# A change to a kernel

A Trainium2 kernel in raw Bass. Each change is traced through the code before it is run; then its result is given, and at the end why.

## The inputs

The reference program's inputs, by name, type and shape:

~~~text
x: float32 [4, 512, 256]
ctx_1024: float32 [4, 64, 256]
L0_attn_q_weight: float32 [256, 16, 16]
L0_attn_v_weight: float32 [256, 16, 16]
L0_attn_out_w: float32 [256, 256]
L0_attn_out_b: float32 [256]
L0_xattn_Wq: float32 [256, 1024]
L0_xattn_bq: float32 [1024]
L0_xattn_Wk: float32 [256, 1024]
L0_xattn_bk: float32 [1024]
L0_xattn_Wv: float32 [256, 1024]
L0_xattn_bv: float32 [1024]
L0_xattn_Wo: float32 [1024, 256]
L0_xattn_bo: float32 [256]
L0_ffn_Ws: float32 [256, 8]
L0_ffn_bs: float32 [8]
L0_ffn_W1: float32 [8, 256, 1024]
L0_ffn_b1: float32 [8, 1024]
L0_ffn_W2: float32 [8, 1024, 256]
L0_ffn_b2: float32 [8, 256]
~~~

## The kernel

This version passes the check below. Parts that the changes do not touch are left out, as marked.

~~~python
def build_program(nc, A, out):
    import concourse.bass as bass
    from concourse import mybir
    from concourse.alu_op_type import AluOpType as ALU
    from contextlib import ExitStack
    import numpy as np
    F32, F32R, BF16 = mybir.dt.float32, mybir.dt.float32r, mybir.dt.bfloat16
    I32, U32 = mybir.dt.int32, mybir.dt.uint32
    ACT = mybir.ActivationFunctionType
    AX = mybir.AxisListType
    P = 128
    T, B, D = A["x"].shape
    ROWS = T * B
    NT = ROWS // P
    NJ = B // P
    MC = D // P
    HS = A["L0_attn_q_weight"].shape[1]
    HD = D // HS
    CB, CK, _ = A["ctx_1024"].shape
# ... lines 20 to 23 left out
    E = A["L0_ffn_Ws"].shape[1]
    CAP = ROWS // E
    F = A["L0_ffn_W1"].shape[2]
    FC = F // P
    NH = CAP // P
# ... lines 29 to 31 left out
    SEARCHES = NBITS // 2
# ... lines 33 to 35 left out
    NV = 5
# ... lines 37 to 46 left out
    class At:
# ... lines 48 to 52 left out
        def within(self, count):
            return not isinstance(self.n, int) or 0 <= self.n < count
        @property
        def slot(self):
# ... lines 57 to 63 left out
    def wait(eng, sem, value):
        if isinstance(value, int) and value <= 0:
            return
        eng.wait_ge(sem, value)
    class Order:
        def __init__(self, eng, sem):
            self.eng, self.sem, self.base, self.k = eng, sem, 0, 0
        def __call__(self, ins):
            self.k += 1
            ins.then_inc(self.sem, 1)
            self.eng.wait_ge(self.sem, self.base + self.k)
# ... lines 75 to 81 left out
    with ctx:
        sem = lambda name: ctx.enter_context(nc.semaphore(name))
        def region(tensors, stack=None):
            got = [(stack or ctx).enter_context(nc.sbuf_tensor(n, s, d)) for n, s, d in tensors]
            return got if len(got) > 1 else got[0]
# ... lines 87 to 97 left out
        blk_ones, blk_tri = region([("blk_ones", [P, P], BF16), ("blk_tri", [P, P], BF16)])
        one_col = region([("one_col", [P, 2], F32)])
        neg_half = region([("neg_half", [P, NT], F32)])
        eps_col, warm = region([("eps_col", [P, 1], F32), ("warm", [P, 1], F32)])
        bias_cols, b1_cols = region([("bias_cols", [P, 3 * NC], F32), ("b1_cols", [P, E * FC], F32)])
        bo_bc, ws_sb, bs_bc = region([("bo_bc", [P, D], F32), ("ws_sb", [P, MC, E], F32), ("bs_bc", [P, E], F32)])
        stats, mv, rstd = region([("stats", [P, NT, 6], F32), ("mv", [P, NT, 2], F32), ("rstd", [P, NT], F32)])
        nmean = region([("nmean", [P, NT], F32)])
        stats3, mv3, rstd3 = region([("stats3", [P, 2, 6], F32), ("mv3", [P, 2, 2], F32), ("rstd3", [P, 2], F32)])
        mx, sums, rsum = region([("mx", [P, 2, HX], F32), ("sums", [P, 2, HX], F32), ("rsum", [P, 2, HX], F32)])
        gates, idx = region([("gates", [P, E, NH], F32), ("idx", [P, E, NH], U32)])
# ... lines 109 to 116 stand in the diff
        nmean3, neg_one = region([("nmean3", [P, 2], F32), ("neg_one", [P, 1], F32)])
        kT = region([("kT", [P, 2, CB * CK], F32)])
        (X,), (onehot, iota_rep, xg) = overlay(
            [("X", [P, NT, D], F32)],
            [("onehot", [P, 2, P, NT], BF16), ("iota_rep", [P, P, NT], BF16), ("xg", [P, 2, NH, D], F32)])
        (V_T,), (h_hi, h_lo) = overlay(
            [("V_T", [P, NC, CB, CK], F32)],
            [("h_hi", [P, FC, CAP], F32R), ("h_lo", [P, FC, CAP], F32R)])
# ... lines 125 to 143 left out
        (WqT, mixT, _, ctxT, Wv, Wo), late, ffn = overlay(
            [("WqT", [P, NC, D], F32), ("mixT", [P, MC, T, P], F32), ("room", [P, 2 * D], F32),
             ("ctxT", [P, MC, CB * CK], F32), ("Wv", [P, MC, HK], F32),
             ("Wo", [P, NC, D], F32)],
            [("prob", [P, 2, HX, CK], F32), ("xn2", [P, 2, D], F32), ("xT_hi", [P, 2, MC, P], F32R),
             ("xT_lo", [P, 2, MC, P], F32R), ("xn3", [P, 2, D], F32),
             ("PT_hi", [P, 2, NC, P], F32R), ("PT_lo", [P, 2, NC, P], F32R)],
# ... lines 151 to 164 stand in the diff
        banks += [q_banks[:, 2 * m:2 * m + 2].rearrange("p a n -> p (a n)") for m in range(2)]
        banks += [bank(i) for i in range(4, 8)]
        ex = banks[7][:, 0:(NP + 1) * HS].rearrange("p (a h) -> p a h", h=HS)
        den = banks[7][:, 128:128 + T * HS].rearrange("p (a h) -> p a h", h=HS)
        rden = banks[7][:, 256:256 + T * HS].rearrange("p (a h) -> p a h", h=HS)
        ld_x = [sem(f"ld_x{j}") for j in range(NJ)]
        ld = {n: sem(f"ld_{n}") for n in ("cols", "ctx", "wqa", "attw", "outb", "small", "wq", "wk", "wv")}
        xn3_stored = sem("xn3_stored")
        x2_stored = sem("x2_stored")
        ident_ready, mask_ready, consts_ready, ones_ready = (
            sem(n) for n in ("ident_ready", "mask_ready", "consts_ready", "ones_ready"))
        pool_order, dve_order = sem("pool_order"), sem("dve_order")
        full = [sem(f"full{b}") for b in range(8)]
        cols_ready, ctxT_ready, owT_ready, MT_ready, Nw_ready = (
            sem(n) for n in ("cols_ready", "ctxT_ready", "owT_ready", "MT_ready", "Nw_ready"))
        WqT_ready, bq_placed, kv_ready = (
            sem(n) for n in ("WqT_ready", "bq_placed", "kv_ready"))
        G_hi_ready, G_ready = (sem(n) for n in ("G_hi_ready", "G_ready"))
        V_ready = sem("V_ready")
        H_hi_ready, H_ready = sem("H_hi_ready"), sem("H_ready")
        var1_ready, rstd1_ready, xn1_ready, xnT_ready, q_ready = (
            sem(n) for n in ("var1_ready", "rstd1_ready", "xn1_ready", "xnT_ready", "q_ready"))
        dif_ready, sq_ready, dist_ready, ex_ready, weighted, summed, scaled, mixed, mixT_ready = (
            sem(n) for n in ("dif_ready", "sq_ready", "dist_ready", "ex_ready", "weighted", "summed", "scaled",
                             "mixed", "mixT_ready"))
        xb_ready, x1_ready, var2_ready, rstd2_ready = (
            sem(n) for n in ("xb_ready", "x1_ready", "var2_ready", "rstd2_ready"))
# ... lines 192 to 201 left out
        def block_turns(what, j):
            bank, by = {"T": (0, xnT_ready), "M": (0, mixT_ready), "q": (2, dif_ready), "y": (0, x1_ready)}[what]
# ... lines 204 to 244 left out
        v3 = lambda ap, a: ap.rearrange("p (a n) -> p a n", a=a)
        raw = lambda ap: ap.bitcast(F32)
# ... lines 247 to 253 left out
        def sp_part1(sp):
            def load_x(j):
                sp.dma_start(X[:, j::NJ, :], x_rows[:, j::NJ, :]).then_inc(ld_x[j], 16)
            load_x(0)
            sp.dma_start(wqa[:], wq_s).then_inc(ld["wqa"], 16)
            sp.dma_start(ctx_sb[:], ctx_rows).then_inc(ld["ctx"], 16)
            sp.dma_start(owa[:], ow_s).then_inc(ld["attw"], 16)
            sp.dma_start(wva[:], wv_s).then_inc(ld["attw"], 16)
            load_x(1)
            load_x(2)
            sp.dma_start(Wq[:], chunked(A["L0_xattn_Wq"])).then_inc(ld["wq"], 16)
            load_x(3)
            sp.dma_start(Wk[:], chunked(A["L0_xattn_Wk"])).then_inc(ld["wk"], 16)
            sp.dma_start(Wv[:], chunked(A["L0_xattn_Wv"])).then_inc(ld["wv"], 16)
            sp.dma_start(Wo[:], chunked(A["L0_xattn_Wo"])).then_inc(xn3_stored, 16)
# ... lines 269 to 284 left out
        def pool_more_tables(pool, order):
# ... lines 286 to 296 left out
            for r in range(SEARCHES):
                ins = g.memset(trials_f[:, r, 1:2], float(4 ** (SEARCHES - 1 - r)))
# ... lines 299 to 308 left out
            g.tensor_scalar(blk_half[:], blk_ones[:], 0.5, None, ALU.mult).then_inc(consts_ready, 1)
        def pool_part1(pool, order):
            g = nc.gpsimd
            def inverse_std(tiles, var_ready, n, done):
# ... lines 313 to 317 left out
                g.tensor_scalar(nmean[:, tiles], nmean[:, tiles], -1.0, None, ALU.mult).then_inc(done, 1)
# ... lines 319 to 325 left out
            for s in range(NJ):
                if s >= 1:
                    pool.wait_ge(scaled, s)
                    g.tensor_tensor(acc[:], acc[:], q[:, (s - 1) % 2], ALU.add).then_inc(mixed, 1)
                pool.wait_ge(xn1_ready, T * (s + 1))
                g.tensor_tensor(X[:, s::NJ, :], X[:, s::NJ, :],
                                outb_bc[:].unsqueeze(1).to_broadcast([P, T, D]), ALU.add).then_inc(xb_ready, 1)
# ... lines 333 to 346 left out
        def act_part1(act):
# ... lines 348 to 356 left out
            def xnT_evac(j):
                for m in range(MC):
                    ps = bank_full(act, f"T{j}{m}")
                    a.activation(xnT[:, m], v3(ps[:], T), ACT.Copy).then_inc(xnT_ready, 1)
            def q_evac(j, *halves):
                if j >= 2:
                    act.wait_ge(mixed, j - 1)
                for m in halves or range(2):
                    ps = bank_full(act, f"q{j}{m}")
                    a.activation(q[:, j % 2, 2 * m:2 * m + 2], v3(ps[:], 2), ACT.Copy).then_inc(q_ready, 1)
# ... lines 367 to 392 left out
            def G_evac(c):
                for h in range(2):
                    ps = bank_full(act, f"G{c}{h}")
                    a.activation(of_head(G_hi, c, h), by_chunk(ps), ACT.Copy, scale=DK ** -0.5).then_inc(G_hi_ready, 1)
# ... lines 397 to 408 left out
            a.activation(ctxT[:], v3(ps[:], MC), ACT.Copy).then_inc(ctxT_ready, 1)
            ps = bank_full(act, "owT")
            a.activation(owT[:], v3(ps[:], MC), ACT.Copy).then_inc(owT_ready, 1)
# ... lines 412 to 415 left out
            a.activation(bias_cols[:], ps[:, 0:3 * NC], ACT.Copy).then_inc(cols_ready, 1)
# ... lines 417 to 449 left out
        def dve_part1(dve, order):
            v = nc.vector
            def statistics(j, var_ready):
                for t in range(T):
                    ins = v.bn_stats(stats[:, t * NJ + j, :], X[:, t * NJ + j, :])
                order(ins)
                for t in range(T):
                    ins = v.bn_aggr(mv[:, t * NJ + j, :], stats[:, t * NJ + j, :])
# ... lines 458 to 465 left out
            def WqT_evac(k):
                ps = v3(bank_full(dve, f"WqT{k}")[:], 2)
                for c in range(2):
                    ins = v.tensor_scalar(WqT[:, 2 * k + c, 0:D - 1], ps[:, c, 0:D - 1], ps[:, c, D - 1:D], None,
# ... lines 470 to 480 left out
            def scale(j):
                dve.wait_ge(summed, j + 1)
                v.tensor_tensor(by_head(acc[:]), by_head(acc[:]),
                                rden.rearrange("p a h -> p (a h)").unsqueeze(2).to_broadcast([P, T * HS, HD]),
                                ALU.mult).then_inc(scaled, 1)
            by_head = lambda ap: ap.rearrange("p a (h d) -> p (a h) d", d=HD)
            def differences(s):
# ... lines 488 to 493 left out
                v.tensor_tensor(w[:, 5:6], q_banks[:, 2:3], Q[:, 1:2], ALU.subtract).then_inc(dif_ready, 1)
            def distances(s):
# ... lines 496 to 498 left out
                v.tensor_reduce(dist[:].rearrange("p a h -> p (a h)"),
                                sq[:].rearrange("p a (h d) -> p (a h) d", d=HD), AX.X, ALU.add).then_inc(dist_ready, 1)
            def weigh(s):
                dve.wait_ge(ex_ready, s + 1)
                for t, first, step in ((0, 0, 1), (1, 4, 1), (2, 1, 2), (3, 2, 1)):
                    ins = v.tensor_reduce(den[:, t], ex[:, first:first + 2 * step + 1:step].rearrange("p a h -> p h a"),
# ... lines 505 to 510 left out
                v.tensor_tensor(by_head(w), by_head(w),
                                ex[:, 0:NP].rearrange("p a h -> p (a h)").unsqueeze(2).to_broadcast([P, NP * HS, HD]),
                                ALU.mult).then_inc(weighted, 1)
            for j in range(NJ):
                dve.wait_ge(ld_x[j], 16)
                statistics(j, var1_ready)
                if j == 1:
                    dve.wait_ge(mask_ready, 1)
                    ps = bank_full(dve, "MT")
                    v.tensor_tensor(MTs[:], v3(ps[:, 0:MC * P], MC), mask16[:].unsqueeze(1).to_broadcast([P, MC, P]),
                                    ALU.mult).then_inc(MT_ready, 1)
# ... lines 522 to 552 left out
            v.tensor_tensor(acc[:], acc[:], q[:, s % 2], ALU.add).then_inc(mixed, 1)
# ... lines 554 to 562 left out
            v.memset(masks[:, 1:2], (1 << LOW_BITS) - 1).then_inc(ones_ready, 1)
# ... lines 564 to 685 left out
        LEAD_T, LEAD, LAG = 3, 2, 1
        steps = lambda a, b: [At(0, k, NJ) for k in range(a, b)]
        DONE = LAG + 1
# ... lines 689 to 698 left out
        def pe_H(pe):
            t = nc.tensor
            def H_chunk(c):
                if c == 0:
                    pe.wait_ge(xn3_stored, 16)
# ... lines 704 to 712 left out
        def act_H(act):
            a = nc.scalar
            def H_chunk(c):
                for m in range(2):
                    ps = bank_full(act, f"H{c}{m}")
                    a.activation(H_hi[:, 2 * m:2 * m + 2, c], v3(ps[:], 2), ACT.Copy).then_inc(H_hi_ready, 1)
            return H_chunk
        def dve_H(dve):
            def H_chunk(c):
                for m in range(2):
                    ps = bank_full(dve, f"H{c}{m}")
                    dve.wait_ge(H_hi_ready, 2 * c + m + 1)
                    nc.vector.tensor_tensor(H_lo[:, 2 * m:2 * m + 2, c], v3(ps[:], 2), raw(H_hi[:, 2 * m:2 * m + 2, c]),
                                            ALU.subtract).then_inc(H_ready, 1)
            return H_chunk
        xn2_ready, T_full, xT_hi_ready, xT_ready = (sem(n) for n in ("xn2_ready", "T_full", "xT_hi_ready", "xT_ready"))
        scores_full, max_ready, shifted, exp_ready, rsum_ready, prob_ready = (
            sem(n) for n in ("scores_full", "max_ready", "shifted", "exp_ready", "rsum_ready", "prob_ready"))
        PT_full, PT_hi_ready, PT_ready = sem("PT_full"), sem("PT_hi_ready"), sem("PT_ready")
# ... lines 732 to 737 stand in the diff
            t.matmul(out_ps, hi, rhs_lo, start=False, stop=False)
            return t.matmul(out_ps, lo, rhs_hi, start=False, stop=last_one)
        def pe_step(pe, k):
            t = nc.tensor
            nxt, new, cur, done = k + LEAD_T, k + LEAD, k, k + (-DONE)
# ... lines 743 to 745 left out
            if cur.within(NT):
                s, n = cur.slot, cur.n
                pe.wait_ge(prob_ready, n + 1)
                wait(pe, PT_ready, 2 * n)
# ... lines 750 to 757 left out
            if nxt.within(NT):
                s, n = nxt.slot, nxt.n
                pe.wait_ge(xn2_ready, n + 1)
                wait(pe, xT_ready, n)
                for m in range(MC):
# ... lines 763 to 769 stand in the diff
                    mm = t.transpose(banks[6][:, D + m * P:D + (m + 1) * P], xn3[:, s, m * P:(m + 1) * P], ident[:])
            mm.then_inc(T_full, 1)
            if new.within(NT):
                s, n, b = new.slot, new.n, new.group
                pe.wait_ge(xT_ready, n + 1)
                wait(pe, shifted, n - 1)
                if n < 2:
                    pe.wait_ge(H_ready, max(H_last[2 * s:2 * s + 2]))
                for g in range(2):
                    cols = slice(g * 512, (g + 1) * 512)
# ... lines 780 to 783 left out
            if cur.within(NT):
                s, n, b = cur.slot, cur.n, cur.group
                wait(pe, x2_ready, n)
# ... lines 787 to 805 left out
        def act_step(act, k, H_chunk):
            a = nc.scalar
            ahead, nxt, new, cur, old, done = k + LEAD_T + 1, k + LEAD_T, k + LEAD, k, k + (-LAG), k + (-DONE)
            if cur.within(NT):
                s, n = cur.slot, cur.n
                for g in range(2):
                    act.wait_ge(PT_full, 2 * n + g + 1)
                    a.activation(PT_hi[:, s, 4 * g:4 * g + 4], v3(banks[4 + g][:], 4), ACT.Copy).then_inc(PT_hi_ready, 1)
            if done.within(NT):
                s, n = done.slot, done.n
                act.wait_ge(T_full, n + DONE + LEAD_T + 1)
                a.activation(xn3T[:, s], v3(banks[6][:, D:2 * D], MC), ACT.Copy).then_inc(xn3T_ready, 1)
            if nxt.within(NT):
                s, n = nxt.slot, nxt.n
                act.wait_ge(T_full, n + 1)
                wait(act, scores_full, n - 1)
                a.activation(xT_hi[:, s], v3(banks[6][:, 0:D], MC), ACT.Copy).then_inc(xT_hi_ready, 1)
            if ahead.within(NT) and ahead.n >= len(H_STEPS):
                s, n = ahead.slot, ahead.n
                act.wait_ge(T_full, n - 1)
                a.activation(xn2[:, s, 0:D - 1], X[:, n, 0:D - 1], ACT.Identity, bias=nmean[:, n:n + 1],
# ... lines 827 to 833 stand in the diff
                a.activation(xn3[:, s], X[:, n, :], ACT.Identity, bias=nmean3[:, s:s + 1],
                             scale=rstd3[:, s:s + 1]).then_inc(xn3_ready, 1)
            if new.within(NT):
                s, n = new.slot, new.n
                if k in H_STEPS and k.n in H_BEFORE_EXP:
                    H_chunk(H_BEFORE_EXP[k.n])
                act.wait_ge(shifted, n + 1)
                a.activation(prob[:, s], prob[:, s], ACT.Exp).then_inc(exp_ready, 1)
        def pool_step(pool, k, order):
            g = nc.gpsimd
            nxt, old, normed = k + LEAD_T, k + (-LAG), k + 1
            if old.within(NT):
# ... lines 846 to 855 stand in the diff
                g.tensor_tensor(prob[:, s], prob[:, s], rsum[:, s].unsqueeze(2).to_broadcast([P, HX, CK]),
                                ALU.mult).then_inc(prob_ready, 1)
            if nxt.within(NT):
                n = nxt.n
                pool.wait_ge(xn2_ready, n + 1)
                g.tensor_tensor(X[:, n, :], X[:, n, :], bo_bc[:], ALU.add).then_inc(x1b_ready, 1)
# ... lines 862 to 864 left out
        W1_loaded, W2_loaded = ([sem(f"{w}_loaded{p}") for p in range(PLACES)] for w in ("W1", "W2"))
        W1_hi_ready, W2_hi_ready, W1_ready, W2_ready, W1_late, W2_late = (
            sem(n) for n in ("W1_hi_ready", "W2_hi_ready", "W1_ready", "W2_ready", "W1_late", "W2_late"))
# ... lines 868 to 879 left out
        def W_high(act, nth):
            e, j, part = half(nth)
            p = e % PLACES
            if j < 2:
                act.wait_ge(scores_full, NJ * (e + 1))
                act.wait_ge(W1_loaded[p], 16)
                nc.scalar.activation(W1_hi[:, part, p], W1_raw[:, part, p], ACT.Copy).then_inc(W1_hi_ready, 1)
            else:
                act.wait_ge(out_full, NJ * (e + 1))
                act.wait_ge(W2_loaded[p], 16)
                nc.scalar.activation(W2_hi[:, p, part], W2_raw[:, p, part], ACT.Copy).then_inc(W2_hi_ready, 1)
        def W_low(pool, nth):
            e, j, part = half(nth)
# ... lines 893 to 897 left out
            nc.gpsimd.tensor_tensor(lo[at], W[at], raw(hi[at]), ALU.subtract).then_inc(ready, 1)
        def dve_step(dve, k, order):
            v = nc.vector
            nxt, new, cur, old, normed = k + LEAD_T, k + LEAD, k, k + (-LAG), k + 1
            if old.within(NT):
# ... lines 903 to 905 left out
                v.tensor_tensor(X[:, n, :], banks[7][:, 0:D], X[:, n, :], ALU.add).then_inc(x2_ready, 1)
                dve.wait_ge(x2_ready, n + 1)
            def PT_low():
                for g in range(2):
                    dve.wait_ge(PT_hi_ready, 2 * cur.n + g + 1)
                    c = slice(4 * g, 4 * g + 4)
                    v.tensor_tensor(PT_lo[:, cur.slot, c], v3(banks[4 + g][:], 4), raw(PT_hi[:, cur.slot, c]),
                                    ALU.subtract).then_inc(PT_ready, 1)
            if not new.within(NT):
# ... lines 915 to 920 stand in the diff
                    dve.wait_ge(exp_ready, normed.n + 1)
                    order(v.tensor_reduce(sums[:, normed.slot], prob[:, normed.slot], AX.X, ALU.add))
                    v.reciprocal(rsum[:, normed.slot], sums[:, normed.slot]).then_inc(rsum_ready, 1)
            else:
                if normed.within(NT):
                    dve.wait_ge(exp_ready, normed.n + 1)
                    last = v.tensor_reduce(sums[:, normed.slot], prob[:, normed.slot], AX.X, ALU.add)
                if old.within(NT):
                    last = v.bn_stats(stats3[:, s], X[:, n, :])
                if old.within(NT) or normed.within(NT):
                    order(last)
                if normed.within(NT):
                    v.reciprocal(rsum[:, normed.slot], sums[:, normed.slot]).then_inc(rsum_ready, 1)
                if old.within(NT):
                    v.bn_aggr(mv3[:, s], stats3[:, s]).then_inc(var3_ready, 1)
                if cur.within(NT):
                    PT_low()
            if nxt.within(NT):
                s, n = nxt.slot, nxt.n
                dve.wait_ge(xT_hi_ready, n + 1)
                v.tensor_tensor(xT_lo[:, s], v3(banks[6][:, 0:D], MC), raw(xT_hi[:, s]), ALU.subtract).then_inc(xT_ready, 1)
            if new.within(NT):
                s, n = new.slot, new.n
                dve.wait_ge(scores_full, n + 1)
                wait(dve, PT_full, 2 * (n - 1))
                for g in range(2):
                    hs = slice(8 * g, 8 * g + 8)
                    ps = v3(sc(s)[g][:], 8)
                    v.tensor_reduce(mx[:, s, hs], ps, AX.X, ALU.max).then_inc(max_ready, 1)
                for g in range(2):
                    hs = slice(8 * g, 8 * g + 8)
                    ps = v3(sc(s)[g][:], 8)
                    dve.wait_ge(max_ready, 2 * n + g + 1)
                    ins = v.tensor_tensor(prob[:, s, hs], ps, mx[:, s, hs].unsqueeze(2).to_broadcast([P, 8, CK]),
                                          ALU.subtract)
# ... lines 956 to 962 stand in the diff
                    sp.wait_ge(x2_ready, n + 1)
                    sp.dma_start(out_rows[:, n - NJ + 1:n + 1, :], X[:, n - NJ + 1:n + 1, :]).then_inc(x2_stored, 16)
                    sp.wait_ge(out_full, n + 1)
                    load_W2(sp, n // NJ)
                if n % NJ == 1:
                    sp.wait_ge(scores_full, NJ * (n // NJ + 1))
                    load_W1(sp, n // NJ)
# ... lines 970 to 973 left out
        def act_part2(act):
            H_of = act_H(act)
            def H_chunk(c):
                for nth, chunks in enumerate(H_BEFORE_ACT):
                    if c == chunks[0]:
                        act.wait_ge(rstd2_ready, nth + 1)
                        wait(act, T_full, nth - 1)
# ... lines 981 to 991 left out
        tried_ready, signs_ready = sem("tried_ready"), sem("signs_ready")
        shifted3, exp3_ready, probs_ready, keysT_full, count_full, count_ready = (
            sem(n) for n in ("shifted3", "exp3_ready", "probs_ready", "keysT_full", "count_full",
                             "count_ready"))
        ranks_ready, offsets_full, pos_ready, posT_full, vals_split = (
            sem(n) for n in ("ranks_ready", "offsets_full", "pos_ready", "posT_full", "vals_split"))
        iota_ready = sem("iota_ready")
        flat3 = lambda ap: ap.rearrange("p a b -> p (a b)")
# ... lines 1000 to 1009 left out
        def dve_part3(dve, order):
            v = nc.vector
            dve.wait_ge(logits_full, DONE)
            order(v.tensor_tensor(logits[:], v3(banks[7][:, D:D + NT * E], NT),
                                  bs_bc[:].unsqueeze(1).to_broadcast([P, NT, E]), ALU.add))
            order(v.tensor_reduce(rowmax[:], logits[:], AX.X, ALU.max))
            v.tensor_tensor(logits[:], logits[:], rowmax[:].unsqueeze(2).to_broadcast([P, NT, E]),
                            ALU.subtract).then_inc(shifted3, 1)
            dve.wait_ge(exp3_ready, 1)
            order(v.tensor_reduce(rowmax[:], logits[:], AX.X, ALU.add))
# ... lines 1020 to 1029 stand in the diff
            dve.wait_ge(tried_ready, 1)
            tried, searched = trials_f[:, 0], high[:]
            for r in range(SEARCHES):
                for b in range(1, 3):
                    ins = v.tensor_scalar(flags_all[:, b - 1], searched, tried[:, b:b + 1], None, ALU.is_ge, ALU.add,
                                          accum_out=cnt[:, b - 1:b])
                ins.then_inc(count_ready, 1)
                new = r + 1 in (HIGH_ROUNDS, SEARCHES)
                if r == 0:
                    v.tensor_tensor(bits[:, 1], patterns, masks[:, 1:2].to_broadcast([P, P]), ALU.bitwise_and)
# ... lines 1040 to 1049 left out
                if not new:
                    v.scalar_tensor_tensor(out=trial[:], in0=steps_f[:, r], scalar=reached[:], in1=known,
                                           op0=ALU.mult, op1=ALU.add).then_inc(tried_ready, 1)
                    dve.wait_ge(tried_ready, r + 2)
                    tried = trial
                else:
                    order(v.scalar_tensor_tensor(out=thr[:], in0=step, scalar=reached[:], in1=tried[:, 0:1],
                                                 op0=ALU.mult, op1=ALU.add))
                if r + 1 == HIGH_ROUNDS:
                    v.scalar_tensor_tensor(out=keys[:], in0=high[:], scalar=thr[:], in1=low[:],
                                           op0=ALU.subtract, op1=ALU.add).then_inc(tried_ready, 1)
                    dve.wait_ge(tried_ready, r + 2)
# ... lines 1062 to 1091 stand in the diff
            v.tensor_scalar(halves[0][:, a:b], second[:, a:b], 0.5, None, ALU.is_lt)
            order(v.tensor_scalar(halves[1][:, a:b], second[:, a:b], 0.5, None, ALU.is_ge))
            for h in range(NH):
                v.tensor_tensor(vals_h[:, a:b, :, h], vals[:, a:b],
                                halves[h][:, a:b].unsqueeze(3).to_broadcast([P, b - a, NT, NV]), ALU.mult)
        def act_part3(act):
            act.wait_ge(shifted3, 1)
            nc.scalar.activation(logits[:], logits[:], ACT.Exp).then_inc(exp3_ready, 1)
# ... lines 1100 to 1111 left out
        def pool_part3(pool, order):
# ... lines 1113 to 1125 left out
            order(g.tensor_tensor(rest[:], rest[:], vals[:, :, :, 3], ALU.subtract))
            g.tensor_copy(vals[:, :, :, 4], rest[:]).then_inc(vals_split, 1)
        def pe_part3(pe):
            t = nc.tensor
            pe.wait_ge(probs_ready, 1)
            t.transpose(banks[0][:, 0:P], flat3(probs[:]), ident[:]).then_inc(keysT_full, 1)
            for r in range(SEARCHES):
                pe.wait_ge(count_ready, r + 1)
                t.matmul(banks[1][:, 0:3], blk_ones[:], cnt[:], start=True, stop=False)
# ... lines 1135 to 1153 stand in the diff
            sp.wait_ge(logits_full, DONE)
            sp.wait_ge(xn3_stored, 16 * NT + 16)
            sp.dma_start(b2_bc[:], row_broadcast(A["L0_ffn_b2"].rearrange("e d -> (e d)"), E * D)
                         .rearrange("p (e d) -> p e d", e=E)).then_inc(b2_loaded, 16)
            for e in range(PLACES, E):
                sp.wait_ge(up_full, (FC // 2) * (e - PLACES + 1))
                load_W1(sp, e)
                sp.wait_ge(down_full, NH * (e - PLACES + 1))
                load_W2(sp, e)
# ... lines 1163 to 1180 stand in the diff
            for x in FIRST_LISTS[:-1]:
                list_of(x)
            transposes(EXPERTS[0])
            list_of(FIRST_LISTS[-1])
            for k in EXPERTS:
# ... lines 1186 to 1192 stand in the diff
                        bank = banks[f // 2]
                        if f % 2 == 0:
                            wait(pe, h_ready, (FC // 2) * (e - 1) + f // 2 + 1)
# ... lines 1196 to 1201 stand in the diff
                            mm.then_inc(up_full, 1)
                if nxt.within(E):
                    transposes(nxt)
                for h in range(NH):
                    if cur.within(E):
                        e, s = cur.n, cur.slot
                        if h == 0:
                            wait_W2(pe, e)
                        wait(pe, y_ready, NH * (e - 1) + h + 1)
                        for f in range(FC):
                            if h == 0 and f % 2 == 0:
                                pe.wait_ge(h_ready, (FC // 2) * e + f // 2 + 1)
                            hs = slice(h * P, (h + 1) * P)
                            mm = product3(banks[6 + h][:, 0:D], h_hi[:, f, hs], h_lo[:, f, hs], W2_hi[:, p, f], W2_lo[:, p, f],
                                          f == 0, f == FC - 1)
                            if ahead.within(E) and h == NH - 1 and f == FC // 2 - 1:
                                list_of(ahead)
                        mm.then_inc(down_full, 1)
        def act_part4(act):
            a = nc.scalar
            def xgT_high(x):
# ... lines 1223 to 1229 stand in the diff
                if cur.within(E):
                    e = cur.n
                    for g in range(FC // 2):
                        n = (FC // 2) * e + g
                        act.wait_ge(up_full, n + 1)
                        wait(act, h_ready, n - 1)
                        for f in (2 * g, 2 * g + 1):
                            ins = a.activation(hbuf[:, g % 2, f % 2], banks[g][:, (f % 2) * CAP:(f % 2 + 1) * CAP],
                                               ACT.Gelu_apprx_tanh, bias=b1_cols[:, e * FC + f:e * FC + f + 1])
                        ins.then_inc(gelu_ready, 1)
                if nxt.within(E):
                    xgT_high(nxt)
                if cur.within(E) and PLACES <= (k + 3).n < E:
# ... lines 1243 to 1245 left out
                    for m in range(MC):
                        a.activation(W1_hi[:, m, p], W1_raw[:, m, p], ACT.Copy).then_inc(W1_hi_ready, 1)
                    act.wait_ge(W2_loaded[p], 32)
                    for part in (slice(0, FC // 2), slice(FC // 2, FC)):
                        a.activation(W2_hi[:, p, part], W2_raw[:, p, part], ACT.Copy).then_inc(W2_hi_ready, 1)
        def pool_part4(pool, order):
            g = nc.gpsimd
            def gather(x):
                e, s = x.n, x.slot
                pool.wait_ge(idx_ready, e + 1)
                wait(pool, xgT_full, e - 1)
# ... lines 1257 to 1263 stand in the diff
            for k in EXPERTS:
                nxt2, cur = k + 2, k
                if nxt2.within(E):
                    gather(nxt2)
                if cur.within(E):
# ... lines 1269 to 1271 left out
                    for h in range(NH):
                        pool.wait_ge(y_ready, NH * e + h + 1)
                        if h == 0:
                            wait(pool, added, 16 * NH * e)
                        g.indirect_dma_start(out_flat, bass.IndirectOffsetOnAxis(ap=idx[:, e, h:h + 1], axis=0),
                                             ybuf[:, h], None, bounds_check=ROWS - 1, oob_is_err=True,
                                             compute_op=ALU.add).then_inc(added, 16)
            pool.wait_ge(added, 16 * NH * E)
        def dve_part4(dve, order):
            v = nc.vector
            dve.wait_ge(iota_ready, 1)
            def outputs(e):
                dve.wait_ge(b2_loaded, 16)
                wait(dve, added, 16 * NH * e)
                for h in range(NH):
                    ins = v.tensor_scalar(ybuf[:, h], b2_bc[:, e], gates[:, e, h:h + 1], None, ALU.mult)
                ins.then_inc(yb_ready, 1)
                dve.wait_ge(yb_ready, e + 1)
                for h in range(NH):
                    dve.wait_ge(down_full, NH * e + h + 1)
                    v.scalar_tensor_tensor(out=ybuf[:, h], in0=banks[6 + h][:, 0:D], scalar=gates[:, e, h:h + 1],
                                           in1=ybuf[:, h], op0=ALU.mult, op1=ALU.add).then_inc(y_ready, 1)
            LOW_AT = [[(1, 3)], [(2, 3)], [(1, 4), (2, 4)], [(1, 5)], [(2, 5), (1, 6)], [(2, 6), (1, 7)], [(2, 7)], []]
            def W_low_late(layer, e):
                p = e % PLACES
                W, hi, lo, hi_ready, late = ((W1_raw, W1_hi, W1_lo, W1_hi_ready, W1_late) if layer == 1 else
                                             (W2_raw, W2_hi, W2_lo, W2_hi_ready, W2_late))
                dve.wait_ge(hi_ready, 2 * (e + 1))
                at = (slice(None), slice(None), p) if layer == 1 else (slice(None), p)
# ... lines 1301 to 1308 stand in the diff
                order(v.tensor_copy(list_sb[:, s], v3(banks[5][:, 0:NH * NV], NH)))
                v.scalar_tensor_tensor(out=idx[:, e], in0=list_sb[:, s, :, 0], scalar=float(P), in1=list_sb[:, s, :, 1],
                                       op0=ALU.mult, op1=ALU.add).then_inc(idx_ready, 1)
# ... lines 1312 to 1320 stand in the diff
            split_vals_beside_pool(2, E, order)
            onehot_of(FIRST_LISTS[2])
            onehot_of(FIRST_LISTS[3])
            read_list(FIRST_LISTS[2])
            xgT_low(EXPERTS[0])
            read_list(FIRST_LISTS[3])
            for k in EXPERTS:
                ahead, nxt, cur = k + LISTS_AHEAD, k + 1, k
                if cur.within(E):
                    e = cur.n
                    for g_ in range(FC // 2):
                        n = (FC // 2) * e + g_
                        dve.wait_ge(gelu_ready, n + 1)
                        if g_ == 0:
                            wait(dve, down_full, NH * e)
                        fs = slice(2 * g_, 2 * g_ + 2)
                        v.tensor_copy(h_hi[:, fs], hbuf[:, g_ % 2]).then_inc(h_hi_ready, 1)
                        dve.wait_ge(h_hi_ready, n + 1)
                        v.tensor_tensor(h_lo[:, fs], hbuf[:, g_ % 2], raw(h_hi[:, fs]), ALU.subtract).then_inc(h_ready, 1)
# ... lines 1340 to 1399 left out
~~~

## The check

Each version is built for the chip and then run in the instruction-level simulator with its race detector on. The run must end, and the outputs must be finite and agree with the reference within bounds. A version can fail by a data race, a semaphore race, a deadlock, NaN or inf, wrong values, a read of memory that it has not written, or a refusal by the build. The simulator fills memory that was never written with NaN and refuses most reads of bytes that still belong to an earlier tile.

## Change 1, to the kernel above

~~~diff
--- before.py
+++ after.py
@@ -109,8 +109,7 @@
         trials_f, steps_f, turned = region([("trials_f", [P, SEARCHES, 5], F32), ("steps_f", [P, SEARCHES, 5], F32),
                                             ("turned", [P, 5], F32)])
         blk_half, sgn, signs = region([("blk_half", [P, P], BF16), ("sgn", [P, 1], BF16), ("signs", [P, P], BF16)])
-        masks, bits, high, low = region([("masks", [P, 2], I32), ("bits", [P, 2, P], I32), ("high", [P, P], F32),
-                                         ("low", [P, P], F32)])
+        masks, high, low = region([("masks", [P, 2], I32), ("high", [P, P], F32), ("low", [P, P], F32)])
         probs = region([("probs", [P, E, NT], F32)])
         flags_all = region([("flags_all", [P, 3, P], BF16)])
         xn3T = region([("xn3T", [P, 2, MC, P], F32)])
@@ -151,14 +150,13 @@
             [("xgT_hi", [P, 2, MC, CAP], F32R), ("xgT_lo", [P, 2, MC, CAP], F32R), ("hbuf", [P, 2, 2, CAP], F32),
              ("ybuf", [P, 2, D], F32), ("keys", [P, P], F32), ("thr", [P, 1], F32), ("trial", [P, 5], F32),
              ("base", [P, 5], F32), ("reached", [P, 1], F32), ("flags", [P, 3], F32),
-             ("cnt", [P, 3], BF16), ("gt", [P, P], F32),
-             ("eq", [P, P], F32), ("rank_gt", [P, P], F32), ("rank_eq", [P, P], F32), ("ones_f", [P, P], F32),
+             ("cnt", [P, 3], BF16), ("taken", [P, 2, P], F32), ("ranks", [P, 2, P], F32), ("ones_f", [P, 2, P], F32),
              ("offs", [P, 4], F32), ("vals", [P, E, NT, NV], BF16), ("vals_h", [P, E, NT, NH, NV], BF16),
              ("posm", [P, E, NT], BF16), ("second", [P, E, NT], F32), ("list_sb", [P, 2, NH, NV], F32),
              ("rest", [P, E, NT], F32), ("b2_bc", [P, E, D], F32), ("logits", [P, NT, E], F32), ("rowmax", [P, NT], F32)])
         prob, xn2, xT_hi, xT_lo, xn3, PT_hi, PT_lo = late
-        (xgT_hi, xgT_lo, hbuf, ybuf, keys, thr, trial, base, reached, flags, cnt, gt, eq,
-         rank_gt, rank_eq, ones_f, offs, vals, vals_h, posm, second, list_sb, rest, b2_bc, logits, rowmax) = ffn
+        (xgT_hi, xgT_lo, hbuf, ybuf, keys, thr, trial, base, reached, flags, cnt, taken,
+         ranks, ones_f, offs, vals, vals_h, posm, second, list_sb, rest, b2_bc, logits, rowmax) = ffn
         bank = lambda i: ctx.enter_context(nc.psum_tensor(f"bank{i}", [P, 512], F32))
         banks = [bank(0), bank(1)]
         q_banks = ctx.enter_context(nc.psum_tensor("q_banks", [P, T, D], F32))
@@ -732,6 +730,9 @@
         x1b_ready, out_full, x2_ready, var3_ready, rstd3_ready, xn3_ready = (
             sem(n) for n in ("x1b_ready", "out_full", "x2_ready", "var3_ready", "rstd3_ready", "xn3_ready"))
         xn3T_ready, logits_full = sem("xn3T_ready"), sem("logits_full")
+        last_xn3_ready = sem("last_xn3_ready")
+        def xn3_of(n):
+            return (xn3_ready, n + 1) if n < NT - 1 else (last_xn3_ready, 1)
         def product3(out_ps, hi, lo, rhs_hi, rhs_lo, first, last_one):
             t = nc.tensor
             t.matmul(out_ps, hi, rhs_hi, start=first, stop=False)
@@ -763,7 +764,7 @@
                     mm = t.transpose(banks[6][:, m * P:(m + 1) * P], xn2[:, s, m * P:(m + 1) * P], ident[:])
             if done.within(NT):
                 s, n = done.slot, done.n
-                pe.wait_ge(xn3_ready, n + 1)
+                pe.wait_ge(*xn3_of(n))
                 if not nxt.within(NT):
                     pe.wait_ge(xT_ready, NT)
                 for m in range(MC):
@@ -827,7 +828,7 @@
                              scale=rstd[:, n:n + 1]).then_inc(xn2_ready, 1)
             for nth in halves_at(k):
                 W_high(act, nth)
-            if old.within(NT):
+            if old.within(NT - 1):
                 s, n = old.slot, old.n
                 act.wait_ge(rstd3_ready, n + 1)
                 act.wait_ge(xn3_stored, 16 * n + 16)
@@ -846,10 +847,14 @@
                 s, n = old.slot, old.n
                 pool.wait_ge(var3_ready, n + 1)
                 order(g.tensor_tensor(rstd3[:, s:s + 1], mv3[:, s, 1:2], eps_col[:], ALU.add))
-                g.tensor_tensor(nmean3[:, s:s + 1], mv3[:, s, 0:1], neg_one[:], ALU.mult)
-                order(g.tensor_tensor(rstd3[:, s:s + 1], rstd3[:, s:s + 1], neg_half[:, 0:1], ALU.pow))
-                g.tensor_tensor(nmean3[:, s:s + 1], nmean3[:, s:s + 1], rstd3[:, s:s + 1],
-                                ALU.mult).then_inc(rstd3_ready, 1)
+                if n == NT - 1:
+                    g.tensor_tensor(rstd3[:, s:s + 1], rstd3[:, s:s + 1], neg_half[:, 0:1],
+                                    ALU.pow).then_inc(rstd3_ready, 1)
+                else:
+                    g.tensor_tensor(nmean3[:, s:s + 1], mv3[:, s, 0:1], neg_one[:], ALU.mult)
+                    order(g.tensor_tensor(rstd3[:, s:s + 1], rstd3[:, s:s + 1], neg_half[:, 0:1], ALU.pow))
+                    g.tensor_tensor(nmean3[:, s:s + 1], nmean3[:, s:s + 1], rstd3[:, s:s + 1],
+                                    ALU.mult).then_inc(rstd3_ready, 1)
             if normed.within(NT):
                 s, n = normed.slot, normed.n
                 pool.wait_ge(rsum_ready, n + 1)
@@ -915,6 +920,12 @@
                 if old.within(NT):
                     order(v.bn_stats(stats3[:, s], X[:, n, :]))
                     v.bn_aggr(mv3[:, s], stats3[:, s]).then_inc(var3_ready, 1)
+                    if n == NT - 1:
+                        dve.wait_ge(var3_ready, NT)
+                        dve.wait_ge(rstd3_ready, NT)
+                        dve.wait_ge(xn3_stored, 16 * NT)
+                        v.tensor_scalar(xn3[:, s], X[:, n, :], mv3[:, s, 0:1], rstd3[:, s:s + 1], ALU.subtract,
+                                        ALU.mult).then_inc(last_xn3_ready, 1)
                 if cur.within(NT):
                     PT_low()
                 if normed.within(NT):
@@ -956,7 +967,7 @@
                 ins.then_inc(shifted, 1)
         def sp_part2(sp):
             for n in range(NT):
-                sp.wait_ge(xn3_ready, n + 1)
+                sp.wait_ge(*xn3_of(n))
                 sp.wait_ge(xn3_stored, 16 * n + 16)
                 sp.dma_start(xn3_tiles[:, n, :], xn3[:, n % 2]).then_inc(xn3_stored, 16)
                 if n % NJ == NJ - 1:
@@ -1020,10 +1031,12 @@
             order(v.reciprocal(rowmax[:], rowmax[:]))
             v.tensor_tensor(probs[:].rearrange("p e i -> p i e"), logits[:],
                             rowmax[:].unsqueeze(2).to_broadcast([P, NT, E]), ALU.mult).then_inc(probs_ready, 1)
-            v.memset(ones_f[:], 1.0)
+            order(v.memset(ones_f[:], 1.0))
+            v.memset(ones_f[:, 1, 0:1], 0.0)
             dve.wait_ge(keysT_full, 1)
             dve.wait_ge(ones_ready, 1)
             patterns = banks[0][:, 0:P].bitcast(I32)
+            bits = v3(banks[0][:, P:3 * P].bitcast(I32), 2)
             order(v.tensor_tensor(bits[:, 0], patterns, masks[:, 0:1].to_broadcast([P, P]), ALU.bitwise_and))
             v.memset(cnt[:, 2:3], float(P // 2))
             v.tensor_copy(high[:], bits[:, 0]).then_inc(tried_ready, 1)
@@ -1062,30 +1075,28 @@
                     tried, searched = trials_f[:, r + 1], keys[:]
             t_f = thr[:]
             dve.wait_ge(xn3_stored, 16 * NT + 16)
-            v.tensor_scalar(gt[:], keys[:], t_f, None, ALU.is_gt)
-            order(v.tensor_scalar(eq[:], keys[:], t_f, None, ALU.is_equal))
-            v.tensor_tensor_scan(rank_gt[:], ones_f[:], gt[:], 0.0, ALU.mult, ALU.add)
-            order(v.tensor_tensor_scan(rank_eq[:], ones_f[:], eq[:], 0.0, ALU.mult, ALU.add))
-            v.tensor_copy(cnt[:, 0:1], rank_gt[:, P - 1:P])
-            v.tensor_copy(cnt[:, 1:2], rank_eq[:, P - 1:P]).then_inc(ranks_ready, 1)
+            v.tensor_scalar(taken[:, 0], keys[:], t_f, None, ALU.is_gt)
+            order(v.tensor_scalar(taken[:, 1], keys[:], t_f, None, ALU.is_equal))
+            order(v.tensor_tensor_scan(flat3(ranks[:]), flat3(ones_f[:]), flat3(taken[:]), 0.0, ALU.mult, ALU.add))
+            v.tensor_copy(cnt[:, 0:2], ranks[:, :, P - 1]).then_inc(ranks_ready, 1)
             dve.wait_ge(offsets_full, 1)
-            order(v.tensor_copy(offs[:, 0:3], banks[1][:, 8:11]))
-            order(v.tensor_tensor(offs[:, 1:2], offs[:, 1:2], offs[:, 2:3], ALU.add))
-            v.scalar_tensor_tensor(out=rank_gt[:], in0=rank_gt[:], scalar=offs[:, 0:1], in1=gt[:], op0=ALU.add, op1=ALU.mult)
-            order(v.scalar_tensor_tensor(out=rank_eq[:], in0=rank_eq[:], scalar=offs[:, 1:2], in1=eq[:],
-                                         op0=ALU.add, op1=ALU.mult))
-            v.tensor_tensor(keys[:], rank_gt[:], rank_eq[:], ALU.add).then_inc(pos_ready, 1)
+            order(v.tensor_copy(offs[:, 0:2], banks[1][:, 8:10]))
+            for k in range(2):
+                ins = v.scalar_tensor_tensor(out=ranks[:, k], in0=ranks[:, k], scalar=offs[:, k:k + 1], in1=taken[:, k],
+                                             op0=ALU.add, op1=ALU.mult)
+            order(ins)
+            v.tensor_tensor(keys[:], ranks[:, 0], ranks[:, 1], ALU.add).then_inc(pos_ready, 1)
             dve.wait_ge(posT_full, 1)
             posT = v3(banks[0][:, 0:P], E)
             order(v.tensor_scalar(second[:], posT, P + 0.5, None, ALU.is_ge))
             order(v.scalar_tensor_tensor(out=posm[:], in0=second[:], scalar=-float(P), in1=posT, op0=ALU.mult, op1=ALU.add))
             dve.wait_ge(vals_split, 1)
-            split_vals(0, 2, order)
-        def split_vals(a, b, order):
-            v = nc.vector
-            both = second[:, a:b].unsqueeze(3).to_broadcast([P, b - a, NT, NV])
-            order(v.tensor_tensor(vals_h[:, a:b, :, 1], vals[:, a:b], both, ALU.mult))
-            v.tensor_tensor(vals_h[:, a:b, :, 0], vals[:, a:b], vals_h[:, a:b, :, 1], ALU.subtract)
+            split_vals_by_position(0)
+        def split_vals_by_position(e):
+            posT = v3(banks[0][:, 0:P], E)[:, e].unsqueeze(2).to_broadcast([P, NT, NV])
+            for h, op in enumerate((ALU.is_lt, ALU.is_ge)):
+                nc.vector.scalar_tensor_tensor(out=vals_h[:, e, :, h], in0=posT, scalar=P + 0.5, in1=vals[:, e],
+                                               op0=op, op1=ALU.mult)
         def split_vals_beside_pool(a, b, order):
             v = nc.vector
             halves = [v3(banks[1][:, (h + 1) * P:(h + 2) * P], E) for h in range(NH)]
@@ -1135,19 +1146,23 @@
                 pe.wait_ge(signs_ready, r + 1)
                 t.matmul(banks[1][:, 2:3], blk_half[:], sgn[:], start=False, stop=True).then_inc(count_full, 1)
             pe.wait_ge(ranks_ready, 1)
-            t.matmul(banks[1][:, 8:10], blk_tri[:], cnt[:, 0:2], start=True, stop=True)
-            t.matmul(banks[1][:, 10:11], blk_ones[:], cnt[:, 0:1], start=True, stop=True).then_inc(offsets_full, 1)
+            t.matmul(banks[1][:, 8:10], blk_tri[:], cnt[:, 0:2], start=True, stop=False)
+            t.matmul(banks[1][:, 9:10], blk_ones[:], cnt[:, 0:1], start=False, stop=True).then_inc(offsets_full, 1)
             pe.wait_ge(pos_ready, 1)
             t.transpose(banks[0][:, 0:P], keys[:], ident[:]).then_inc(posT_full, 1)
         onehot_ready, list_full, idx_ready, gates_ready = (
             sem(n) for n in ("onehot_ready", "list_full", "idx_ready", "gates_ready"))
-        gathered = [sem("gathered0"), sem("gathered1")]
+        gathered = [[sem(f"gathered{s}{h}") for h in range(NH)] for s in range(2)]
         xgT_full, xgT_hi_ready, xgT_ready = sem("xgT_full"), sem("xgT_hi_ready"), sem("xgT_ready")
         gelu_ready, h_hi_ready, h_ready, y_ready, yb_ready, b2_loaded = (
             sem(n) for n in ("gelu_ready", "h_hi_ready", "h_ready", "y_ready", "yb_ready", "b2_loaded"))
         up_full, down_full = sem("up_full"), sem("down_full")
         added = sem("added")
         EXPERTS = [At(0, e, 2) for e in range(E)]
+        def xgT_parts(e):
+            return MC + e
+        def chunks_of(e):
+            return [slice(m, m + 1) for m in range(MC)] if e == 0 else [slice(0, MC)]
         LISTS_AHEAD = 4
         FIRST_LISTS = [At(0, e, 2) for e in range(LISTS_AHEAD)]
         def sp_part4(sp):
@@ -1163,18 +1178,21 @@
         def pe_part4(pe):
             t = nc.tensor
             def list_of(x):
-                pe.wait_ge(onehot_ready, x.n + 1)
+                pe.wait_ge(onehot_ready, x.n + 1 if x.n == 0 else x.n + 2)
                 wait(pe, gates_ready, x.n)
                 for i in range(NT):
+                    if x.n == 0 and i == NT // 2:
+                        pe.wait_ge(onehot_ready, 2)
                     mm = t.matmul(banks[5][:, 0:NH * NV], onehot[:, x.slot, :, i],
                                   vals_h[:, x.n, i].rearrange("p h v -> p (h v)"), start=i == 0, stop=i == NT - 1)
                 mm.then_inc(list_full, 1)
             def transposes(x):
                 e, s = x.n, x.slot
-                pe.wait_ge(gathered[s], 32 * (e // 2 + 1))
-                wait(pe, xgT_ready, e)
-                for m in range(MC):
-                    for h in range(NH):
+                if e > 0:
+                    pe.wait_ge(xgT_ready, xgT_parts(e - 1))
+                for h in range(NH):
+                    pe.wait_ge(gathered[s][h], 16 * (e // 2 + 1))
+                    for m in range(MC):
                         mm = t.transpose(banks[4][:, m * CAP + h * P:m * CAP + (h + 1) * P],
                                          xg[:, s, h, m * P:(m + 1) * P], ident[:])
                 mm.then_inc(xgT_full, 1)
@@ -1186,7 +1204,7 @@
                 ahead, nxt, cur = k + LISTS_AHEAD, k + 1, k
                 if cur.within(E):
                     e, s = cur.n, cur.slot
-                    pe.wait_ge(xgT_ready, e + 1)
+                    pe.wait_ge(xgT_ready, xgT_parts(e) if e > 0 else 1)
                     p = e % PLACES
                     wait_W1(pe, e)
                     for f in range(FC):
@@ -1196,6 +1214,8 @@
                         o = bank[:, (f % 2) * CAP:(f % 2 + 1) * CAP]
                         fs = slice(f * P, (f + 1) * P)
                         for m in range(MC):
+                            if e == 0 and f == 0 and m == MC - 1:
+                                pe.wait_ge(xgT_ready, xgT_parts(0))
                             mm = product3(o, W1_hi[:, m, p, fs], W1_lo[:, m, p, fs], xgT_hi[:, s, m], xgT_lo[:, s, m],
                                           m == 0, m == MC - 1)
                         if f % 2:
@@ -1223,7 +1243,8 @@
                 e, s = x.n, x.slot
                 act.wait_ge(xgT_full, e + 1)
                 wait(act, up_full, (FC // 2) * (e - 1))
-                a.activation(xgT_hi[:, s], v3(banks[4][:], MC), ACT.Copy).then_inc(xgT_hi_ready, 1)
+                for m in chunks_of(e):
+                    a.activation(xgT_hi[:, s, m], v3(banks[4][:], MC)[:, m], ACT.Copy).then_inc(xgT_hi_ready, 1)
             xgT_high(EXPERTS[0])
             for k in EXPERTS:
                 nxt, cur = k + 1, k
@@ -1257,7 +1278,7 @@
                 for h in range(NH):
                     g.indirect_dma_start(xg[:, s, h], None, xn3_dram,
                                          bass.IndirectOffsetOnAxis(ap=idx[:, e, h:h + 1], axis=0),
-                                         bounds_check=ROWS - 1, oob_is_err=False).then_inc(gathered[s], 16)
+                                         bounds_check=ROWS - 1, oob_is_err=False).then_inc(gathered[s][h], 16)
             pool.wait_ge(xn3_stored, 16 * NT + 16)
             gather(EXPERTS[0])
             gather(EXPERTS[1])
@@ -1301,8 +1322,11 @@
                 v.tensor_tensor(lo[at], W[at], raw(hi[at]), ALU.subtract).then_inc(late, 1)
             def onehot_of(x):
                 wait(dve, list_full, x.n - 1)
-                v.tensor_tensor(onehot[:, x.slot], posm[:, x.n].unsqueeze(1).to_broadcast([P, P, NT]), iota_rep[:],
-                                ALU.is_equal).then_inc(onehot_ready, 1)
+                for part in (slice(0, NT // 2), slice(NT // 2, NT)) if x.n == 0 else (slice(0, NT),):
+                    tiles = part.stop - part.start
+                    v.tensor_tensor(onehot[:, x.slot, :, part],
+                                    posm[:, x.n, part].unsqueeze(1).to_broadcast([P, P, tiles]), iota_rep[:, :, part],
+                                    ALU.is_equal).then_inc(onehot_ready, 1)
             def read_list(x):
                 e, s = x.n, x.slot
                 dve.wait_ge(list_full, e + 1)
@@ -1312,9 +1336,12 @@
                 v.tensor_reduce(gates[:, e], list_sb[:, s, :, 2:NV], AX.X, ALU.add).then_inc(gates_ready, 1)
             def xgT_low(x):
                 e, s = x.n, x.slot
-                dve.wait_ge(xgT_hi_ready, e + 1)
-                v.tensor_tensor(xgT_lo[:, s], v3(banks[4][:], MC), raw(xgT_hi[:, s]), ALU.subtract).then_inc(xgT_ready, 1)
+                for m in chunks_of(e):
+                    dve.wait_ge(xgT_hi_ready, m.stop if e == 0 else xgT_parts(e))
+                    v.tensor_tensor(xgT_lo[:, s, m], v3(banks[4][:], MC)[:, m], raw(xgT_hi[:, s, m]),
+                                    ALU.subtract).then_inc(xgT_ready, 1)
             onehot_of(FIRST_LISTS[0])
+            split_vals_by_position(1)
             onehot_of(FIRST_LISTS[1])
             read_list(FIRST_LISTS[0])
             read_list(FIRST_LISTS[1])
~~~

### Trace

1. The diff, in order.
- SBUF `bits` goes. `gt/eq` become `taken[P,2,P]`, `rank_gt/rank_eq` become `ranks[P,2,P]`, and `ones_f` doubles.
- `last_xn3_ready` and `xn3_of` are new. PE and SP use them, ACT stops at tile NT-2, Pool makes only `rstd3` for the last tile, and DVE writes the last `xn3`.
- `bits` moves to bank 0, columns 128 to 383. There is one scan of 256, and `offs` comes from two matmuls into bank 1, columns 8 and 9.
- `split_vals_by_position` reads `posT` in bank 0.
- `gathered` becomes four semaphores. `onehot_ready` gets two increments for expert 0.
- `xgT_hi_ready` and `xgT_ready` get MC increments for expert 0, whose bank 4 is evacuated in chunks.

2. Space. `bits` frees 1024 bytes per partition. In the overlay, the old `gt, eq, rank_gt, rank_eq, ones_f` take 5 × 512 = 2560 bytes and the new three take 3 × 1024 = 3072. The net change is smaller by 512 even if that overlay member is the largest.

3. Sizes. `probs[P,E,NT]` is transposed as P columns, so E·NT = 128. The four bank-6 slots `0:D` and `D:2D` in 512 columns give D = 256 and MC = 2. `ROWS = NT·128` and `CAP = ROWS/E` with NH = 2 (banks 6 and 7) give CAP = 256, E = 8, NT = 16.

4. Is the last `xn3` reached exactly once? LAG = 1, so old.n = 15 at k = 16. `new` is then 18, outside NT, and the DVE branch `if not new.within(NT)` is taken. `old.within(NT - 1)` excludes ACT there. ACT increments `xn3_ready` 15 times, and the printed waits through `xn3_of` ask at most 15, then `last_xn3_ready` 1.

5. Are the operands complete? DVE waits `var3_ready` 16 for its own `bn_aggr`. Pool's `pow` raises `rstd3_ready` to 16 after an ordered add. X was completed under `x2_ready`. The scalars are two fp32 `[P,1]` operands, which share a dtype as VectorE requires.

6. May DVE overwrite `xn3` slot 1, last holding tile 13? Store 13 has landed once `xn3_stored` is 16 + 14·16 = 240. DVE waits 16·16 = 256, which needs store 14. PE also reads tile 13 in its step 15. `T_full` is k + 4 after step k, so it is 19 after step 15. ACT waits 13 + 2 + 3 + 1 = 19 before writing tile 14, SP stores 14 after that, and DVE sees 256 after the store. The chain closes both readers.

7. Could the new DVE waits form a cycle? At k = 16, `cur` and `normed` are outside NT. Pool needs only `var3_ready` 16, already issued. SP reaches store 14 without tile 15. No printed line closes a cycle.

8. `bits` in PSUM. The writes are int32, legal for VectorE at 4 bytes. Each AND has one PSUM input (`patterns`) and one SBUF input. PE's search matmuls go to bank 1, and `posT` overwrites bank 0 columns 0:128 only after `pos_ready`. The reader of `bits[:, 1]` lies in the omitted lines.

9. The scan. At index 128 the multiplier is 0, so state = 0·old + taken, which restarts the ranks. For indices 1 to 127 and 129 to 255 it is 1. The two memsets of `ones_f` are ordered. `ranks[:, :, P - 1]` is the two totals, at most 128, exact in bf16.

10. Offsets. The first matmul clears the bank's bits and sets columns 8 and 9. The second, with `start=False`, adds the greater-than total to column 9. That equals the old `offs[1] + offs[2]`. Column 8 is untouched.

11. The value split. `posT[:, e]` broadcasts to [P,16,5] and matches `vals[:, e]` and `vals_h[:, e, :, h]`. It reads one PSUM operand. Expert 1's split precedes its onehot. PE first overwrites bank 0 after `xgT_ready` 1, which DVE raises later in its queue. Experts 2 onward still use `second`.

12. Onehot counts. Expert 0 makes 1 and 2; PE waits 1, then 2 at i = 8. Expert 1 makes 3, awaited as 1 + 2. Expert 7 makes 9, awaited as 9. The halves written and read for expert 0 are disjoint elements.

13. Gathers. Expert 4 in slot 0 waits `gathered[0][h]` at 48, the third increment by 16. Pool's next gather to a slot waits for `xgT_full`, so no later increment can fill an earlier wait.

14. xgT counts. Expert 0 gives 1, 2; expert 1 gives 3 = MC + 1; expert 7 gives 9. The waits `xgT_parts(e)` agree. For f = 0, PE reads chunk 0 after 1 and chunk 1 after 2.

15. Who touches bank 4 meanwhile? ACT runs, for expert 0, `for m in chunks_of(e)` with `a.activation(xgT_hi[:, s, m], v3(banks[4][:], MC)[:, m], ...)`. Chunk 0 is columns 0:256 and raises `xgT_hi_ready` to 1. ACT then issues chunk 1, columns 256:512 of the same 2 KiB bank, with no wait between.

16. DVE runs `dve.wait_ge(xgT_hi_ready, m.stop ...)` with m.stop = 1, then reads `v3(banks[4][:], MC)[:, 0:1]`. Does anything order this against ACT's chunk 1? DVE waits for 1, not 2, and ACT does not wait on `xgT_ready`. Nothing does. The bytes are disjoint and both are reads, so no value hazard exists by address.

17. The Trainium skill's PSUM page says that ScalarE and VectorE accesses to one bank and quadrant at once raise a collision, reads against reads and disjoint columns included. Both reads cover all 128 partitions. Before the change one ACT read of the whole bank ended before DVE's began. For experts 1 to 7 it still does. Expert 0 alone loses that order, and ACT's chunk 1 follows chunk 0 immediately, so overlap is the expected schedule.

18. Weighing. The counts, the scan, the offsets and the last `xn3` chain all close. The unordered ACT and DVE reads of bank 4 for expert 0 remain. They are a bank conflict by the chip's rule; whether the detector also counts read pairs is the uncertain part. The forecast is a conflict report there, with a pass as the close alternative.

Verdict before the run: it fails with a data race (chance of passing: 44 in 100).

### Result

The version failed with a data race.

~~~text
PsumBankConflict: PSUM bank conflict (core 0): DVE READ(bank4) and the earlier Activation READ(bank4) both use PSUM bank 4, partitions 0-31, and nothing orders them: the earlier instruction is Activation instruction #263 and engine DVE is only synchronized with Activation instructions through #262.
Prior Instruction I-1230 : ACT Activation out=[dt.float32r@xgT_hi_set+256:[[1024, 128], [1, 256]]] in=[dt.float32@bank4_set+256:[[512, 128], [1, 256]], 0, 1, 0] func=ActivationFunctionType.Copy  update:S[xgT_hi_ready]++1
Current Instruction I-2298 : DVE TensorTensor wait:S[xgT_hi_ready]>=1 out=[dt.float32r@xgT_lo_set:[[1024, 128], [1, 256]]] in=[dt.float32@bank4_set:[[512, 128], [1, 256]], dt.float32@xgT_hi_set:[[1024, 128], [1, 256]]] op=AluOpType.subtract  update:S[xgT_ready]++1
~~~

## Trying a fix

Step 16 found it: Activation #263 is the chunk 1 copy, reading bank 4 from column 256, and DVE I-2298 waits only for `xgT_hi_ready` 1, hence #262. A repair must make DVE await both copies; its subtractions and `xgT_ready` increments can stay chunked.

~~~diff
--- before.py
+++ after.py
@@ -1338,5 +1338,5 @@
                 e, s = x.n, x.slot
                 for m in chunks_of(e):
-                    dve.wait_ge(xgT_hi_ready, m.stop if e == 0 else xgT_parts(e))
+                    dve.wait_ge(xgT_hi_ready, xgT_parts(e))
                     v.tensor_tensor(xgT_lo[:, s, m], v3(banks[4][:], MC)[:, m], raw(xgT_hi[:, s, m]),
                                     ALU.subtract).then_inc(xgT_ready, 1)
~~~

For expert 0 the wait becomes MC + 0 = 2, so both ACT reads of bank 4 precede either DVE read. Expert 1 still waits 3. ACT needs nothing from DVE between its two copies, so no cycle arises, and PE can still start on chunk 0 at `xgT_ready` 1. PE's next transposes await both subtractions. The remaining risk is a later fault that this report hid, such as one in the left-out lines; a pass is likely. Chance of passing: 88 in 100.

The patched version passed the check.

The pass confirms that awaiting both ACT copies orders the reads of bank 4; the patched version was not run on a chip. This cures the fault: the chunked subtractions and PE's start on chunk 0 stay. It gives up DVE's first subtraction beside ACT's second copy, as the two shared a bank. The try's "must make DVE await both copies" is too strong: with DVE's waits left as change 1 has them, making ACT wait for `xgT_ready` 1 before its second copy would order the reads too. That is untested, and added to the patch above it would deadlock, since DVE would wait for the second copy before its first increment.

## Why change 1 failed

The deciding rule is the one on the Trainium skill's PSUM page: two engines may not use one bank and quadrant at once, reads against reads and disjoint columns included. The passing kernel had one whole-bank ACT copy per expert, and DVE waited for it. A chip would be harmed whenever the reads overlap: the page measured such pairs raising the error, mostly with wrong data.

The trace in hindsight. The trace's forecast was right, and steps 15 to 17 decided it. Step 3 is false in saying that the bank-6 slots "give D = 256": `0:D` and `D:2D` are two ranges, each written in pieces of 128 columns, and fitting them in 512 columns shows only that D is at most 256. Its sizes still hold, since the message prints a row of 512 for bank 4, a chunk offset of 256 and a row of 1024 for `xgT_hi`, which gives MC = 2 and CAP = 256. Step 8 left the reader of `bits[:, 1]` to omitted lines. Step 17's "overlap is the expected schedule" is a guess about timing; the message reports only missing order. The result settles step 18's doubt: the checker counts read pairs. The patched version's pass shows that no further fault stood behind this one in the check.

To carry over. When one PSUM bank's evacuation is split so that a second engine may start after the first part, check whether the first engine's next part still uses that bank and quadrant; disjoint columns and read-only access do not help.
